# A change to a kernel

A Trainium2 kernel in raw Bass. Each change is traced through the code before it is run; then its result is given, and at the end why.

## The inputs

From the reference program:

~~~python
kernel_name = 'mk_xattn_ffn_d1_seqx_r4_aff8f9'
~~~

The reference program's inputs, by name, type and shape:

~~~text
x: float32 [4, 512, 512]
ctx_1024: float32 [4, 512, 256]
fside_BxSx2_0: float32 [4, 512, 2]
L0_xattn_Wq: float32 [512, 512]
L0_xattn_Wkv: float32 [256, 1024]
L0_xattn_Wout: float32 [512, 512]
L0_xattn_bout: float32 [512]
L0_ffn_w_fc: float32 [2048, 512]
L0_ffn_w_proj: float32 [512, 2048]
~~~

## The kernel

This version passes the check below. Parts that the changes do not touch are left out, as marked.

~~~python
import math
from contextlib import ExitStack
import concourse.bass as bass
from concourse import mybir
F32 = mybir.dt.float32
BF16 = mybir.dt.bfloat16
F16 = mybir.dt.float16
ACT = mybir.ActivationFunctionType
ALU = mybir.AluOpType
AX = mybir.AxisListType
P = 128
BATCH, SEQ, DIM, CTX = 4, 512, 512, 256
# ... lines 13 to 16 left out
CHUNKS = SEQ // P
KX, KC = DIM // P, CTX // P
KF = FFN // P
GH = 4
HG = HEADS // GH
GROUPS = BATCH * HG
GW = GH * HEAD
# ... lines 24 to 33 left out
TURN = 4
class At:
    def __init__(self, turn, k):
        self.turn, self.k = turn, k
        self.looped = not isinstance(turn, int)
        self.n = turn * TURN + k
        self.quad = turn + k // TURN
    def back(self, by):
        return At(self.turn, self.k - by)
    def within(self, count):
        return self.looped or 0 <= self.k < count
# ... lines 45 to 47 left out
    def slot(self, m):
        return self.k % m
def run_steps(eng, count, later, head, step):
    for s in range(head):
        step(At(0, s))
    turns = (count - head) // TURN
    with eng.Fori(0, turns) as turn:
        for u in range(TURN):
            step(At(turn, head + u))
    for s in range(head + turns * TURN, count + later):
        step(At(0, s))
def need(eng, semaphore, value):
    if not isinstance(value, int) or value > 0:
        eng.wait_ge(semaphore, value)
def need_apart(eng, semaphore, value, over):
    if not isinstance(value, int) or value > 0:
        eng.wait_ge(semaphore, value).then_inc(over, 1)
# ... lines 65 to 69 left out
    def sem(name):
        return stack.enter_context(nc.semaphore(f"{stage}_{name}"))
    return sb, pb, sem
def project(nc, x, ctx, pos, wq, wkv, w_fc, w_proj, ident, spare, v_all, gammas, limits, q_parts, k_parts):
    with ExitStack() as stack:
        sb, pb, sem = allocators(nc, stack, "project")
# ... lines 76 to 108 left out
        banks = pb("banks", [P, 8, DIM], F32)
        xT_bank, ctxT_bank, v_bank = banks[:, 0], banks[:, 1, 0:CTX], banks[:, 2]
        in_bank = [banks[:, 3], banks[:, 4]]
        turned_bank = [banks[:, 5], banks[:, 6]]
# ... lines 113 to 137 left out
        waited = sem("waited")
        block = stack.enter_context(nc.Block())
        @block.sync
        def _(sp):
# ... lines 142 to 144 left out
            def load_ctx(at):
                need(sp, ctx_turned, at.n - TURN + 1)
                sp.dma_start(ctx_sb[:, at.slot(TURN)], ctx_rows[at.n]).then_inc(ctx_loaded[at.slot(TURN)], 16)
            def load_x(at):
                need(sp, xn_ready, at.n - TURN + 1)
                sp.dma_start(x_sb[:, at.slot(TURN)], x_rows[at.n]).then_inc(x_loaded[at.slot(TURN)], 16)
            def load_piece(at):
                i = at.slot(TURN)
                need(sp, piece_summed, (at.n - TURN + 1) * 2)
                sp.dma_start(ffn_piece[:, i, 0], w_fc.rearrange("(o p) d -> o p d", p=P)[at.n]
                             ).then_inc(piece_loaded[i], 16)
                sp.dma_start(ffn_piece[:, i, 1],
                             w_proj.rearrange("(o p) d -> o p d", p=P)[at.quad, :, i * DIM:(i + 1) * DIM]
                             ).then_inc(piece_loaded[i], 16)
            load_ctx(At(0, 0))
            sp.dma_start(wk_raw, wkv_rows[:, :, 0:DIM]).then_inc(w_loaded["wk"], 16)
            load_x(At(0, 0))
            sp.dma_start(wv_sb[:], wkv_rows[:, :, DIM:2 * DIM]).then_inc(w_loaded["wv"], 16)
            sp.dma_start(w_raw, wq.rearrange("(k p) n -> p k n", p=P)).then_inc(w_loaded["wq"], 16)
            sp.dma_start(pos_sb[:], pos.rearrange("b (c p) a -> p (b c) a", p=P)).then_inc(w_loaded["pos"], 16)
            def store(at):
                pair = at.slot(4) // 2
                for s, where in ((0, k_parts), (1, q_parts)):
                    view = where.rearrange("(b k g) t e c -> b g t e k c", b=BATCH, k=KX)
                    sp.wait_ge(second_done[s], at.n + 1)
                    sp.wait_ge(third_done[s], at.n + 1)
                    for part in range(PARTS):
                        for g in range(2):
                            sp.dma_start(view[at.quad, g, part, :, :, pair * 2 * P:(pair + 1) * 2 * P],
                                         parts[g * GW:(g + 1) * GW, pair, s, part]).then_inc(parts_stored[pair], 16)
            def step(at):
# ... lines 176 to 182 left out
            run_steps(sp, TILES, 6, 8, step)
            for pair in range(2):
                sp.wait_ge(parts_stored[pair], PAIR_STORES * BATCH + START)
        @block.tensor
        def _(pe):
            def turn_inputs(at):
                r = at.slot(2)
                pe.wait_ge(ctx_loaded[at.slot(TURN)], at.quad * 16 + 16)
                need(pe, ctxT_saved, at.n)
                for k in range(KC):
                    mm = nc.tensor.transpose(ctxT_bank[:, k * P:(k + 1) * P],
                                             ctx_sb[:, at.slot(TURN), k * P:(k + 1) * P], ident[:])
                mm.then_inc(ctx_turned, 1)
                pe.wait_ge(xn_ready, at.n + 1)
                need(pe, xT_saved, at.n)
                for k in range(KX):
                    mm = nc.tensor.transpose(xT_bank[:, k * P:(k + 1) * P], xn[:, r, k * P:(k + 1) * P], ident[:])
                mm.then_inc(x_turned, 1)
            def product(out, lhs, rhs, blocks, done):
                for k in range(blocks):
                    mm = nc.tensor.matmul(out, lhs[:, k * P:(k + 1) * P], rhs[:, k, :],
                                          start=(k == 0), stop=(k == blocks - 1))
                mm.then_inc(done, 1)
# ... lines 206 to 216 left out
            def turn_rotated(at):
                for s in range(2):
                    pe.wait_ge(summed[s], at.n + 1)
                    need(pe, rest_done[s], at.n)
                    for k in range(KX):
                        mm = nc.tensor.transpose(turned_bank[s][:, k * P:(k + 1) * P],
                                                 rotated[s][:, k * P:(k + 1) * P], ident[:])
                    mm.then_inc(turned[s], 1)
            pe.wait_ge(w_ordered, 2)
            pe.wait_ge(w_loaded["wv"], 16)
            def step(at):
# ... lines 228 to 235 left out
            run_steps(pe, TILES, 4, 5, step)
# ... lines 237 to 240 left out
        def _(dve):
# ... lines 242 to 285 left out
            def statistics(at):
                r = at.slot(2)
                dve.wait_ge(x_loaded[at.slot(TURN)], at.quad * 16 + 16)
                dve.bn_stats(stats[:, r], x_sb[:, at.slot(TURN)]).then_inc(stats_done, 1)
                need_apart(dve, stats_done, at.n + 1, waited)
                need_apart(dve, xn_ready, at.n - 1, waited)
# ... lines 292 to 298 left out
            def rope_products(at, s):
                table = lambda t, w: t.unsqueeze(1).unsqueeze(3).to_broadcast([P, HG, w, GH])
# ... lines 301 to 303 left out
                view = lambda t: t.rearrange("p (g d h) -> p g d h", g=HG, h=GH)
                pairs = lambda t, r: t.rearrange("p (g a r h) -> p g a r h", g=HG, r=2, h=GH)[:, :, :, r]
# ... lines 306 to 324 left out
            def step(at):
# ... lines 326 to 336 left out
            run_steps(dve, TILES, 4, 5, step)
            weigh_ffn()
        @block.scalar
        def _(act):
# ... lines 341 to 343 left out
            def order_weights():
                order = lambda t, k: t.rearrange("p k (g h d) -> p (k g) d h", h=GH, d=HEAD)
                plain = lambda t: t.rearrange("p k (g d h) -> p (k g) d h", h=GH, d=HEAD)
                act.wait_ge(w_loaded["wk"], 16)
                nc.scalar.copy(plain(wk_sb[:]), order(wk_raw, KC)).then_inc(w_ordered, 1)
                act.wait_ge(w_loaded["wq"], 16)
                nc.scalar.copy(plain(wq_sb[:]), order(w_raw, KX)).then_inc(w_ordered, 1)
            def save_inputs(at):
# ... lines 352 to 354 left out
                nc.scalar.copy(ctxT[:, r], ctxT_bank).then_inc(ctxT_saved, 1)
                act.wait_ge(x_turned, at.n + 1)
                need(act, projected[1], at.n - 1)
                nc.scalar.copy(xT[:, r], xT_bank).then_inc(xT_saved, 1)
            def save_v(at):
                need_apart(act, v_projected, at.n + 1, waited)
                out = v_all[:].rearrange("p (b g) c e -> p b c g e", b=BATCH)[:, at.quad, at.slot(CHUNKS)]
                nc.scalar.copy(out, v_bank.rearrange("p (g e) -> p g e", g=HG)).then_inc(v_saved, 1)
            def first_two(at, s):
                pair = at.slot(4) // 2
                need(act, parts_stored[pair], at.quad * PAIR_STORES + START)
                act.wait_ge(turned[s], at.n + 1)
                nc.scalar.copy(part_now(at, s, 0), turned_bank[s].rearrange("p (k c) -> p k c", k=KX)
                               ).then_inc(first_done[s], 1)
                act.wait_ge(rest_done[s], at.n + 1)
                nc.scalar.copy(part_now(at, s, 1), rest[s][:].rearrange("p (k c) -> p k c", k=KX)
                               ).then_inc(second_done[s], 1)
            def sum_pieces(at):
                act.wait_ge(piece_loaded[at.slot(TURN)], at.quad * 32 + 32)
                for w in range(2):
                    nc.scalar.activation(ffn_abs[:, w], ffn_piece[:, at.slot(TURN), w], ACT.Abs,
                                         accum_out=abs_sums[:, w, at.n:at.n + 1] if not at.looped else
                                         abs_sums[:, w, bass.ds(at.n, 1)]).then_inc(piece_summed, 1)
            order_weights()
            act.wait_ge(angles_ready, 1)
            nc.scalar.activation(sine[:].rearrange("p t a -> p (t a)"), angle[:].rearrange("p t a f -> p (t a f)"),
                                 ACT.Sin).then_inc(sines_ready, 1)
            nc.scalar.activation(cosine[:].rearrange("p t a r -> p (t a) r"),
                                 shifted[:].unsqueeze(2).to_broadcast([P, TILES * ANGLES, 2]),
                                 ACT.Sin).then_inc(sines_ready, 1)
            def step(at):
                if at.back(2).within(TILES):
                    save_inputs(at.back(2))
                if at.back(4).within(TILES):
                    first_two(at.back(4), 0)
                if at.back(3).within(TILES):
                    save_v(at.back(3))
                if at.back(4).within(TILES):
                    first_two(at.back(4), 1)
                if at.back(4).within(TILES):
                    sum_pieces(at.back(4))
            run_steps(act, TILES, 4, 5, step)
        @block.gpsimd
        def _(pool):
            def spread(at):
                r = at.slot(2)
                need_apart(pool, stats_ready, at.n + 1, waited)
                need_apart(pool, xn_ready, at.n - 1, waited)
                pool.tensor_scalar(rstd[:, r, 0:1], moments[:, r, 1:2], LN_EPS, None, ALU.add).then_inc(power_ready, 1)
                pool.wait_ge(power_ready, at.n + 2)
                pool.tensor_tensor(rstd[:, r, 1:2], rstd[:, r, 0:1], half_power[:], ALU.pow).then_inc(rstd_ready, 1)
            def sum_products(at, s):
                pool.wait_ge(multiplied[s], at.n + 1)
                need(pool, turned[s], at.n)
                pool.tensor_tensor(rotated[s][:], straight[s][:], crossed[s][:], ALU.add).then_inc(summed[s], 1)
            def last_part(at, s):
                half = at.slot(2)
                now = lambda part: parts[:, at.slot(4) // 2, s, part, :, half * P:(half + 1) * P]
                pool.wait_ge(second_done[s], at.n + 1)
                pool.tensor_tensor(now(2), rest[s][:].rearrange("p (k c) -> p k c", k=KX), now(1),
                                   ALU.subtract).then_inc(third_done[s], 1)
            pool.memset(half_power[:], -0.5).then_inc(power_ready, 1)
            pool.memset(ones[:], 1.0).then_inc(ones_ready, 1)
            for pair in range(2):
                pool.sem_inc(parts_stored[pair], START)
            def step(at):
                if at.within(TILES):
                    spread(at)
                if at.back(3).within(TILES):
                    sum_products(at.back(3), 0)
                if at.back(4).within(TILES):
                    last_part(at.back(4), 0)
                    last_part(at.back(4), 1)
                if at.back(3).within(TILES):
                    sum_products(at.back(3), 1)
            run_steps(pool, TILES, 4, 5, step)
def attend(nc, w_fc, w_proj, identb, ident16, limits, v_all, q_parts, k_parts, o_all, wT):
    with ExitStack() as stack:
        sb, pb, sem = allocators(nc, stack, "attend")
        q_stack = sb("q_stack", [P, TURN, GH, SEQ], BF16)
        k_stack = sb("k_stack", [P, TURN, GH, SEQ], BF16)
        probs = sb("probs", [P, CHUNKS, GH, SEQ], F32)
        v_ones = sb("v_ones", [P, 2, CHUNKS, GH, 2 * HEAD], F32)
        maxima = sb("maxima", [P, 2, GH * CHUNKS], F32)
        neg_max = sb("neg_max", [P, 2, GH * CHUNKS], F32)
        max_parts = sb("max_parts", [P, 2, 2 * GH * CHUNKS], BF16)
        max_rows = sb("max_rows", [2 * GH * CHUNKS, 2, P], BF16)
        raw = sb("raw", [P, 2, DIM], F32)
        below = sb("below", [P, DIM], F16)
        ternary = sb("ternary", [P, 2, DIM], F16)
# ... lines 445 to 452 stand in the diff
        ones_ready, v_staged = sem("ones_ready"), sem("v_staged")
        scores_ready, scores_read = sem("scores_ready"), sem("scores_read")
        neg_ready, high_ready, split_ready = sem("neg_ready"), sem("high_ready"), sem("split_ready")
# ... lines 456 to 470 stand in the diff
        def _(sp):
            def load_stacks(at):
                slot = at.slot(TURN)
                need(sp, st_ready, (at.n - TURN + 1) * 16)
                for stack_sb, where, runs in (
                    (q_stack, q_parts, ((0, 0, 3), (3, 0, 2), (5, 0, 1))),
                    (k_stack, k_parts, ((0, 1, 1), (1, 0, 1), (2, 0, 1), (3, 0, 3))),
                ):
                    src = where[at.n].rearrange("t (d h) c -> (t d) (h c)", h=GH)
                    for to, part, count in runs:
                        sp.dma_start(
                            stack_sb[to * HEAD:(to + count) * HEAD, slot].rearrange("p h c -> p (h c)"),
# ... lines 483 to 489 stand in the diff
                ).then_inc(max_loaded[at.slot(TURN)], 16)
            def load_weight(at):
                half = at.slot(TURN) // 2
                need(sp, ternary_ready, at.n - 1)
                if at.slot(2) == 0:
                    sp.dma_start(raw[:, 0], w_fc.rearrange("(i h p) d -> h i p d", h=2, p=P)[half, at.quad]
                                 ).then_inc(raw_loaded[0], 16)
                else:
                    sp.dma_start(raw[:, 1].rearrange("p (r c) -> p r c", r=2),
                                 w_proj.rearrange("(h r p) (i c) -> h i p r c", h=2, p=P, c=2 * P)[half, at.quad]
                                 ).then_inc(raw_loaded[1], 16)
            def step(at):
                if at.within(GROUPS):
                    load_stacks(at)
                    load_weight(at)
                if at.back(2).within(GROUPS):
                    load_max(at.back(2))
            run_steps(sp, GROUPS, 3, 4, step)
        @block.tensor
        def _(pe):
            def scores(at, j):
# ... lines 511 to 519 stand in the diff
                                          q_stack[0:STACK, slot, head, c * P:(c + 1) * P],
                                          k_stack[0:STACK, slot, head, :], start=True, stop=True)
# ... lines 522 to 531 stand in the diff
                                             ternary[:, at.slot(2), i * P:(i + 1) * P], ident16[:])
                mm.then_inc(weight_turned, 1)
            def scores_turned(at, k):
                c, head, slot = k // GH, k % GH, at.slot(TURN)
                if k == 0:
# ... lines 537 to 543 stand in the diff
                pe.wait_ge(exp_done, at.n * 16 + GH * (c + 1))
                if c == 0:
                    pe.wait_ge(v_staged, at.n + 1)
                    need(pe, o_saved, at.n)
                for j in range(GH):
                    mm = nc.tensor.matmul(PV_BANK[32 * j:32 * j + 32], v_ones[:, at.slot(2), c, j, :],
                                          probs[:, c, j, :], start=(c == 0), stop=(c == CHUNKS - 1))
                mm.then_inc(pv_done, 1)
            def step(at):
                turned, before = at.back(2), at.back(3)
                for c in range(CHUNKS):
                    if turned.within(GROUPS):
                        scores_turned(turned, 4 * c)
                        scores_turned(turned, 4 * c + 1)
                    if at.within(GROUPS):
                        scores(at, 2 * c)
                    if c == 0 and before.within(GROUPS):
                        weigh_v(before, CHUNKS - 1)
                    if c > 0 and turned.within(GROUPS):
                        weigh_v(turned, c - 1)
# ... lines 564 to 598 stand in the diff
                c, head = k // GH, k % GH
                act.wait_ge(st_ready, at.n * 16 + k + 1)
                if head == 0:
                    need(act, pv_done, (at.n - 1) * CHUNKS + c + 1)
                nc.scalar.activation(probs[:, c, head, :], banks[:, ST_BANK[k]], ACT.Exp,
                                     scale=1 / math.sqrt(HEAD)).then_inc(exp_done, 1)
# ... lines 605 to 611 stand in the diff
                for k in range(16):
                    if at.back(2).within(GROUPS):
# ... lines 614 to 621 stand in the diff
            def stage_v(at):
                need(pool, pv_done, (at.n - 1) * CHUNKS)
                pool.tensor_copy(v_ones[:, at.slot(2), :, :, 0:HEAD],
# ... lines 625 to 635 stand in the diff
                pool.tensor_tensor(max_parts[:, r, half:2 * half], neg_max[:, r], max_parts[:, r, 0:half],
                                   ALU.subtract).then_inc(split_ready, 1)
            def ternarise(at):
                w = at.slot(2)
                need_apart(pool, raw_loaded[w], at.use_of_two * 16, waited)
                need_apart(pool, ternary_ready, at.n, waited)
                pool.tensor_scalar(below[:], raw[:, w], limits[:, 1, w:w + 1], None, ALU.is_lt).then_inc(cut, 1)
                need_apart(pool, weight_turned, at.n - 1, waited)
                pool.tensor_scalar(ternary[:, w], raw[:, w], limits[:, 0, w:w + 1], None, ALU.is_gt).then_inc(cut, 1)
                pool.wait_ge(cut, at.n * 2 + 2)
                pool.tensor_tensor(ternary[:, w], ternary[:, w], below[:], ALU.subtract).then_inc(ternary_ready, 1)
            pool.memset(v_ones[:], 1.0).then_inc(ones_ready, 1)
            pool.wait_ge(ones_ready, 1)
            pool.memset(k_stack[STACK:STACK + 2].bitcast(mybir.dt.uint32), 0x3F803F80).then_inc(ones_ready, 1)
            pool.wait_ge(ones_ready, 2)
            def step(at):
                if at.back(1).within(GROUPS):
                    stage_v(at.back(1))
                if at.within(GROUPS):
                    ternarise(at)
                    split_maxima(at)
            run_steps(pool, GROUPS, 2, 4, step)
def mix(nc, x, wout, bout, ident, ident16, o_all, gammas, x1, uT, row_scale):
    with ExitStack() as stack:
        sb, pb, sem = allocators(nc, stack, "mix")
        x_in = sb("x_in", [P, TURN, DIM], F32)
        o_in = sb("o_in", [P, 2, HG, P], F32)
        wout_sb = sb("wout_sb", [P, KX, DIM], F32)
        bout_sb = sb("bout_sb", [P, DIM], F32)
        x_bias = sb("x_bias", [P, 2, DIM], F32)
        inverse = sb("inverse", [P, HEADS], F32)
        attn = sb("attn", [P, 2, DIM], F32)
        attnT = sb("attnT", [P, 2, DIM], F32)
        stats = sb("stats", [P, 6], F32)
        moments = sb("moments", [P, 2, 2], F32)
        powers = sb("powers", [P, 2, 6], F32)
        gamma_128 = sb("gamma_128", [P, 1], F32)
        half_power = sb("half_power", [P, 1], F32)
        centred = sb("centred", [P, DIM], F32)
        absmax = sb("absmax", [P, 4], F32)
        u = sb("u", [P, DIM], F32)
        u_parts = sb("u_parts", [P, 2, 2, DIM], F16)
        banks = pb("banks", [P, 8, DIM], F32)
        rows_bank, attnT_bank, y_bank, uT_bank = banks[:, 0:2], banks[:, 2], banks[:, 3], banks[:, 4].bitcast(F16)
        x_in_loaded = [sem(f"x_in_loaded_{i}") for i in range(TURN)]
        o_in_loaded = [sem(f"o_in_loaded_{i}") for i in range(2)]
        wout_loaded, bout_loaded, power_set = sem("wout_loaded"), sem("bout_loaded"), sem("power_set")
        rows_ready, inverse_ready, attn_ready = sem("rows_ready"), sem("inverse_ready"), sem("attn_ready")
        attn_turned, attnT_saved, y_ready = sem("attn_turned"), sem("attnT_saved"), sem("y_ready")
        x_bias_ready, x1_ready, stats_done, stats_ready = (
            sem("x_bias_ready"), sem("x1_ready"), sem("stats_done"), sem("stats_ready"))
        spread_step, spread_ready, scale_ready = sem("spread_step"), sem("spread_ready"), sem("scale_ready")
        quant_step, u_step, u_ready, u_turned, uT_saved = (
            sem("quant_step"), sem("u_step"), sem("u_ready"), sem("u_turned"), sem("uT_saved"))
        waited = sem("waited")
        block = stack.enter_context(nc.Block())
        @block.sync
        def _(sp):
            x_rows = x.rearrange("b (c p) d -> (b c) p d", p=P)
            sp.dma_start(bout_sb[:], bout.rearrange("(a d) -> a d", a=1).to_broadcast([P, DIM])
                         ).then_inc(bout_loaded, 16)
            def load(at):
                need(sp, x_bias_ready, at.n - TURN + 1)
                sp.dma_start(x_in[:, at.slot(TURN)], x_rows[at.n]).then_inc(x_in_loaded[at.slot(TURN)], 16)
                need(sp, rows_ready, at.n - 1)
                c = at.slot(CHUNKS)
                sp.dma_start(o_in[:, at.slot(2)],
                             o_all[:].rearrange("p (b g) q -> p b g q", b=BATCH)[:, at.quad, :, c * P:(c + 1) * P]
                             ).then_inc(o_in_loaded[at.slot(2)], 16)
            load(At(0, 0))
            sp.dma_start(wout_sb[:], wout.rearrange("(k p) n -> p k n", p=P)).then_inc(wout_loaded, 16)
            for s in range(1, TURN):
                load(At(0, s))
            run_steps(sp, TILES - TURN, 0, 0, lambda at: load(at.back(-TURN)))
        @block.tensor
        def _(pe):
            def turn_sums(at):
                need(pe, attn_ready, at.n)
                pe.wait_ge(o_in_loaded[at.slot(2)], at.use_of_two * 16)
                for g in range(HG):
                    mm = nc.tensor.transpose(rows_bank[:, g // 4, g % 4 * P:(g % 4 + 1) * P],
                                             o_in[:, at.slot(2), g, :], ident[:])
                mm.then_inc(rows_ready, 1)
            def turn_attn(at):
                pe.wait_ge(attn_ready, at.n + 1)
                need(pe, attnT_saved, at.n)
                for k in range(KX):
                    mm = nc.tensor.transpose(attnT_bank[:, k * P:(k + 1) * P],
                                             attn[:, at.slot(2), k * P:(k + 1) * P], ident[:])
                mm.then_inc(attn_turned, 1)
            def project_out(at):
                pe.wait_ge(attnT_saved, at.n + 1)
                need(pe, x1_ready, at.n)
                for k in range(KX):
                    mm = nc.tensor.matmul(y_bank, attnT[:, at.slot(2), k * P:(k + 1) * P], wout_sb[:, k, :],
                                          start=(k == 0), stop=(k == KX - 1))
                mm.then_inc(y_ready, 1)
            def turn_u(at):
                pe.wait_ge(u_ready, at.n + 1)
                need(pe, uT_saved, at.n)
                for part in range(2):
                    for k in range(KX):
                        i = part * KX + k
                        mm = nc.tensor.transpose(uT_bank[:, i * P:(i + 1) * P],
                                                 u_parts[:, at.slot(2), part, k * P:(k + 1) * P], ident16[:])
                mm.then_inc(u_turned, 1)
            pe.wait_ge(wout_loaded, 16)
            def step(at):
# ... lines 744 to 751 left out
            run_steps(pe, TILES, 4, 5, step)
        @block.vector
        def _(dve):
# ... lines 755 to 763 left out
            def add_residual(at):
# ... lines 765 to 767 left out
                need_apart(dve, x1_ready, at.n + 1, waited)
                dve.bn_stats(stats[:], x1[:, at.n]).then_inc(stats_done, 1)
                need_apart(dve, stats_done, at.n + 1, waited)
                need_apart(dve, scale_ready, at.n - 1, waited)
# ... lines 772 to 798 left out
            def step(at):
# ... lines 800 to 805 left out
            run_steps(dve, TILES, 3, 5, step)
        @block.scalar
        def _(act):
            def save_attn(at):
                act.wait_ge(attn_turned, at.n + 1)
                need(act, y_ready, at.n - 1)
                nc.scalar.copy(attnT[:, at.slot(2)], attnT_bank).then_inc(attnT_saved, 1)
            def save_u(at):
                need_apart(act, u_turned, at.n + 1, waited)
                nc.scalar.copy(uT[:, at.n], uT_bank).then_inc(uT_saved, 1)
            def step(at):
# ... lines 817 to 820 left out
            run_steps(act, TILES, 4, 5, step)
        @block.gpsimd
        def _(pool):
            def add_bias(at):
                pool.wait_ge(x_in_loaded[at.slot(TURN)], at.quad * 16 + 16)
# ... lines 826 to 828 left out
            def spread(at):
# ... lines 830 to 832 left out
                def then(ins):
                    count[0] += 1
                    ins.then_inc(spread_step, 1)
                    need_apart(pool, spread_step, at.n * 6 + count[0], waited)
                need_apart(pool, stats_ready, at.n + 1, waited)
                need_apart(pool, scale_ready, at.n - 1, waited)
# ... lines 839 to 848 left out
            def step(at):
# ... lines 850 to 853 left out
            run_steps(pool, TILES, 2, 5, step)
def ffn(nc, ident16, o_all, uT, row_scale, gammas, x1, wT, out):
    with ExitStack() as stack:
        sb, pb, sem = allocators(nc, stack, "ffn")
        spare = o_all[:].rearrange("p g q -> p (g q)")
        h = spare[:, 0:2 * FFN].rearrange("p (s c) -> p s c", s=2)
        h_parts = spare[:, 2 * FFN:4 * FFN].bitcast(F16).rearrange("p (s t c) -> p s t c", s=2, t=2)
        hT = spare[:, 4 * FFN:6 * FFN].bitcast(F16).rearrange("p (s j k r) -> p s j k r", s=2, j=4, r=P)
# ... lines 862 to 871 left out
        banks = pb("banks", [P, 8, DIM], F32)
# ... lines 873 to 880 left out
        waited = sem("waited")
        block = stack.enter_context(nc.Block())
        @block.sync
        def _(sp):
            out_rows = out.rearrange("b (c p) d -> (b c) p d", p=P)
            def store(at):
                sp.wait_ge(y_ready, at.n + 1)
                sp.dma_start(out_rows[at.n], y[:, at.slot(2)]).then_inc(out_stored[at.slot(2)], 16)
            run_steps(sp, TILES, 0, 4, store)
            for i in range(2):
                sp.wait_ge(out_stored[i], 16 * TILES // 2)
        @block.tensor
        def _(pe):
            def expand(at, o):
                need(pe, h_ready, (at.n - 1) * QUARTERS + o + 1)
                for k in range(KX):
                    for part in range(2):
                        mm = nc.tensor.matmul(banks[:, o], uT[:, at.n, (part * KX + k) * P:(part * KX + k + 1) * P],
                                              fcT[:, k, o],
                                              start=(k + part == 0), stop=(k == KX - 1 and part == 1))
                mm.then_inc(fc_ready, 1)
            def turn_h(at, j):
# ... lines 903 to 905 left out
                for i in range(8):
                    first = (j % 2 * 8 + i) * P
                    mm = nc.tensor.transpose(banks[:, 4 + j % 2].bitcast(F16)[:, i * P:(i + 1) * P],
                                             h_parts[:, at.slot(2), j // 2, first:first + P], ident16[:])
                mm.then_inc(h_turned, 1)
            def contract(at):
                pe.wait_ge(hT_saved, at.n * 4 + 4)
                need(pe, y_ready, at.n - 1)
                for k in range(KF):
                    for part in range(2):
                        mm = nc.tensor.matmul(banks[:, 6 + at.slot(2)],
                                              hT[:, at.slot(2), part * 2 + k // 8, k % 8, :], projT[:, k // 2, k % 2],
                                              start=(k + part == 0), stop=(k == KF - 1 and part == 1))
                mm.then_inc(proj_ready, 1)
            def step(at):
# ... lines 921 to 930 left out
            run_steps(pe, TILES, 2, 5, step)
        @block.scalar
        def _(act):
            def activate(at, o):
                need_apart(act, fc_ready, at.n * QUARTERS + o + 1, waited)
                if o == 0:
                    need_apart(act, parts_ready, at.n - 1, waited)
                nc.scalar.activation(h[:, at.slot(2), o * DIM:(o + 1) * DIM], banks[:, o], ACT.Gelu,
                                     scale=row_scale[:, at.n]).then_inc(h_ready, 1)
            def save_turned(at, j):
                act.wait_ge(h_turned, at.n * 4 + j + 1)
                need(act, proj_ready, at.n - 1)
                nc.scalar.copy(hT[:, at.slot(2), j].rearrange("p k r -> p (k r)"),
                               banks[:, 4 + j % 2].bitcast(F16)).then_inc(hT_saved, 1)
            def step(at):
                before = at.back(2)
                for half in range(2):
                    if before.within(TILES):
                        save_turned(before, 2 * half)
                        save_turned(before, 2 * half + 1)
# ... lines 951 to 953 left out
            run_steps(act, TILES, 2, 5, step)
        @block.vector
        def _(dve):
            def statistics(at):
# ... lines 958 to 961 left out
                need_apart(dve, stats_done, at.n * QUARTERS + QUARTERS, waited)
# ... lines 963 to 988 left out
            def finish(at):
# ... lines 990 to 993 left out
                if before.looped or before.n >= 0:
                    dve.wait_ge(out_stored[r], before.use_of_two * 16)
                dve.scalar_tensor_tensor(y[:, r], banks[:, 6 + r], out_scale[:, at.slot(TURN)], x1[:, at.n],
# ... lines 997 to 999 left out
            def step(at):
# ... lines 1001 to 1005 left out
            run_steps(dve, TILES, 3, 5, step)
        @block.gpsimd
        def _(pool):
            def spread(at):
                r = at.slot(2)
                need_apart(pool, stats_ready, at.n + 1, waited)
                need_apart(pool, scale_ready, at.n - 1, waited)
# ... lines 1013 to 1019 left out
            run_steps(pool, TILES, 0, 4, spread)
def xattn_ffn(nc, x, ctx, pos, wq, wkv, wout, bout, w_fc, w_proj, out):
    q_parts = nc.dram_tensor("q_parts", [GROUPS, PARTS, GW, SEQ], BF16).ap()
    k_parts = nc.dram_tensor("k_parts", [GROUPS, PARTS, GW, SEQ], BF16).ap()
    with ExitStack() as stack:
        sb, _, sem = allocators(nc, stack, "xattn_ffn")
        ident = sb("ident", [P, P], F32)
        identh = sb("identh", [P, P], F16)
        identb = sb("identb", [P, P], BF16)
        filled = sem("filled")
        with nc.Block() as block:
            @block.gpsimd
            def _(pool):
                for n, square in enumerate((ident, identh, identb)):
# ... lines 1034 to 1037 left out
        with ExitStack() as attention:
            sb2, _, _ = allocators(nc, attention, "kept")
            o_all = sb2("o_all", [P, GROUPS, SEQ], F32)
            wT = sb2("wT", [P, GROUPS, DIM], F16)
            gammas = sb2("gammas", [P, 2], F32)
            limits = sb2("limits", [P, 2, 2], F32)
            with nc.sbuf_tensor("v_all", [P, GROUPS, CHUNKS, GW], F32) as v_all:
                project(nc, x, ctx, pos, wq, wkv, w_fc, w_proj, ident, o_all, v_all, gammas, limits, q_parts, k_parts)
                attend(nc, w_fc, w_proj, identb, identh, limits, v_all, q_parts, k_parts, o_all, wT)
            x1 = sb2("x1", [P, TILES, DIM], F32)
            uT = sb2("uT", [P, TILES, 2 * DIM], F16)
# ... lines 1049 to 1072 left out
~~~

## The check

Each version is built for the chip and then run in the instruction-level simulator with its race detector on. The run must end, and the outputs must be finite and agree with the reference within bounds. A version can fail by a data race, a semaphore race, a deadlock, NaN or inf, wrong values, a read of memory that it has not written, or a refusal by the build. The simulator fills memory that was never written with NaN and refuses most reads of bytes that still belong to an earlier tile. The race detector takes semaphore waits and drains, with what follows from them, as order. Queue order serves between TensorE's matmuls and transposes, except in the row-tile case below; on another engine it does not order a compute instruction's write after an earlier compute instruction's read, whatever the distance. It also counts as data races, when nothing orders them, two engines on one PSUM bank and 32-partition quadrant, reads included; two matmuls from different row tiles of one tiling mode into one bank and quadrant; and two Pool instructions in which different Q7 cores both read or both write the same 16 partitions, the cores being counted from each operand's start partition. A wait on an engine's compute instruction covers its earlier compute instructions. Most reads of SBUF or PSUM bytes last written under another tensor's name are refused, padding included.

## Change 1, to the kernel above

~~~diff
--- before.py
+++ after.py
@@ -445,8 +445,13 @@
         banks = pb("banks", [P, 8, SEQ], F32)
         score_slot = [banks[:, 0:2], banks[:, 2:4]]
         PV_BANK = banks[:, 7]
-        ST_BANK = [4 + k % 3 for k in range(14)] + [5, 6]
+        HALFWAY = 8
+        RING = [4 + i % 3 for i in range(15)] + [5, 6]
+        TURN_BANK = RING[HALFWAY]
+        ST_BANK = RING[:HALFWAY] + RING[HALFWAY + 1:]
         ST_BEFORE = [max(j for j in range(k - 16, k) if ST_BANK[j % 16] == ST_BANK[k]) for k in range(16)]
+        BEFORE_TURN = max(k for k in range(HALFWAY) if ST_BANK[k] == TURN_BANK)
+        AFTER_TURN = min(k for k in range(HALFWAY, 16) if ST_BANK[k] == TURN_BANK)
         STACK_LOADS = 16 * 7
         stacks_loaded = [sem(f"stacks_loaded_{i}") for i in range(TURN)]
         max_loaded = [sem(f"max_loaded_{i}") for i in range(TURN)]
@@ -456,15 +461,11 @@
         st_ready, exp_done = sem("st_ready"), sem("exp_done")
         pv_done, o_saved = sem("pv_done"), sem("o_saved")
         raw_loaded = [sem(f"raw_loaded_{i}") for i in range(2)]
-        cut, ternary_ready, weight_turned, weight_saved = (
-            sem("cut"), sem("ternary_ready"), sem("weight_turned"), sem("weight_saved"))
-        weight_bank = score_slot[0][:, 1, 0:DIM // 2].bitcast(F16)
-        def score_use(at, j):
-            if at.looped or at.n > 0:
-                return at.n * 9 - 1 + j + (j >= 3)
-            return j
-        def turn_use(at):
-            return at.n * 9 + 11 - (3 if not at.looped and at.n == GROUPS - 1 else 0)
+        cut, ternary_ready = sem("cut"), sem("ternary_ready")
+        max_turned, max_saved, weight_turned, weight_saved = (
+            sem("max_turned"), sem("max_saved"), sem("weight_turned"), sem("weight_saved"))
+        max_bank = banks[0:2 * GH * CHUNKS, TURN_BANK, 0:P // 2].bitcast(BF16)
+        weight_bank = banks[:, TURN_BANK, P // 2:P // 2 + DIM // 2].bitcast(F16)
         waited = sem("waited")
         block = stack.enter_context(nc.Block())
         @block.sync
@@ -483,7 +484,7 @@
                             src[part * HEAD:(part + count) * HEAD],
                         ).then_inc(stacks_loaded[slot], 16)
             def load_max(at):
-                sp.wait_ge(scores_read, turn_use(at) + 1)
+                sp.wait_ge(max_saved, at.n + 1)
                 sp.dma_start(
                     q_stack[STACK:STACK + 2, at.slot(TURN)].rearrange("p h (c q) -> p (h c) q", c=CHUNKS),
                     max_rows[:, at.slot(2)],
@@ -511,9 +512,7 @@
                 head, slot = j // 2, at.slot(TURN)
                 if j == 0:
                     pe.wait_ge(stacks_loaded[slot], at.quad * STACK_LOADS + STACK_LOADS)
-                need(pe, scores_read, score_use(at, j) - (2 if j == 3 and (at.looped or at.n > 0) else 1))
-                if j == 4:
-                    need(pe, weight_saved, at.n)
+                need(pe, scores_read, at.n * 2 * GH + j - 1)
                 for i in range(2):
                     c = j % 2 * 2 + i
                     mm = nc.tensor.matmul(score_slot[j % 2][:, i],
@@ -522,10 +521,9 @@
                 mm.then_inc(scores_ready, 1)
             def turn_max(at):
                 pe.wait_ge(split_ready, at.n + 1)
-                need(pe, scores_read, turn_use(at))
-                out = score_slot[0][0:2 * GH * CHUNKS, 0, 0:P // 2].bitcast(BF16)
-                nc.tensor.transpose(out, max_parts[:, at.slot(2)], identb[:]).then_inc(scores_ready, 1)
-            def turn_weight(at):
+                if at.looped or at.n > 0:
+                    pe.wait_ge(exp_done, (at.n - 1) * 16 + BEFORE_TURN + 1)
+                nc.tensor.transpose(max_bank, max_parts[:, at.slot(2)], identb[:]).then_inc(max_turned, 1)
                 pe.wait_ge(ternary_ready, at.n + 1)
                 for i in range(4):
                     mm = nc.tensor.transpose(weight_bank[:, i * P:(i + 1) * P],
@@ -537,7 +535,12 @@
                     if not at.looped:
                         pe.wait_ge(ones_ready, 2)
                     pe.wait_ge(max_loaded[slot], at.quad * 16 + 16)
-                need(pe, exp_done, at.n * 16 + ST_BEFORE[k] + 1)
+                if k != AFTER_TURN:
+                    need(pe, exp_done, at.n * 16 + ST_BEFORE[k] + 1)
+                elif at.looped or at.n < GROUPS - 1:
+                    pe.wait_ge(weight_saved, at.n + 2)
+                else:
+                    pe.wait_ge(exp_done, at.n * 16 + BEFORE_TURN + 1)
                 nc.tensor.matmul(banks[:, ST_BANK[k]], k_stack[0:STACK + 2, slot, head, c * P:(c + 1) * P],
                                  q_stack[0:STACK + 2, slot, head, :], start=True, stop=True).then_inc(st_ready, 1)
             def weigh_v(at, c):
@@ -564,35 +567,24 @@
                     if turned.within(GROUPS):
                         scores_turned(turned, 4 * c + 2)
                         scores_turned(turned, 4 * c + 3)
+                    if at.within(GROUPS):
+                        scores(at, 2 * c + 1)
                     if c == 1 and at.back(1).within(GROUPS):
                         turn_max(at.back(1))
-                        turn_weight(at.back(1))
-                    if at.within(GROUPS):
-                        scores(at, 2 * c + 1)
             run_steps(pe, GROUPS, 3, 4, step)
         @block.vector
         def _(dve):
             def row_maxima(at, j):
-                dve.wait_ge(scores_ready, score_use(at, j) + 1)
+                dve.wait_ge(scores_ready, at.n * 2 * GH + j + 1)
                 if j == 0:
                     need(dve, split_ready, at.n - 1)
                 dve.tensor_reduce(maxima[:, at.slot(2), 2 * j:2 * j + 2], score_slot[j % 2],
                                   AX.X, ALU.max).then_inc(scores_read, 1)
-            def save_turned(at):
-                dve.wait_ge(scores_ready, turn_use(at) + 1)
-                last = at.back(2)
-                if last.looped or last.n >= 0:
-                    dve.wait_ge(max_loaded[last.slot(TURN)], last.quad * 16 + 16)
-                dve.tensor_copy(max_rows[:, at.slot(2)],
-                                score_slot[0][0:2 * GH * CHUNKS, 0, 0:P // 2].bitcast(BF16)
-                                ).then_inc(scores_read, 1)
             def step(at):
                 for j in range(2 * GH):
-                    if j == 3 and at.back(1).within(GROUPS):
-                        save_turned(at.back(1))
                     if at.within(GROUPS):
                         row_maxima(at, j)
-            run_steps(dve, GROUPS, 3, 4, step)
+            run_steps(dve, GROUPS, 0, 4, step)
         @block.scalar
         def _(act):
             def exponentials(at, k):
@@ -605,7 +597,12 @@
             def save_sums(at):
                 need_apart(act, pv_done, (at.n + 1) * CHUNKS, waited)
                 nc.scalar.copy(o_all[:, at.n], PV_BANK).then_inc(o_saved, 1)
-            def save_weight(at):
+            def save_turned(at):
+                act.wait_ge(max_turned, at.n + 1)
+                last = at.back(2)
+                if last.looped or last.n >= 0:
+                    act.wait_ge(max_loaded[last.slot(TURN)], last.quad * 16 + 16)
+                nc.scalar.copy(max_rows[:, at.slot(2)], max_bank).then_inc(max_saved, 1)
                 need_apart(act, weight_turned, at.n + 1, waited)
                 nc.scalar.copy(wT[:, at.n], weight_bank).then_inc(weight_saved, 1)
             def step(at):
@@ -614,8 +611,8 @@
                         exponentials(at.back(2), k)
                     if k == 1 and at.back(3).within(GROUPS):
                         save_sums(at.back(3))
-                    if k == 6 and at.back(1).within(GROUPS):
-                        save_weight(at.back(1))
+                    if k == HALFWAY - 1 and at.back(1).within(GROUPS):
+                        save_turned(at.back(1))
             run_steps(act, GROUPS, 3, 4, step)
         @block.gpsimd
         def _(pool):
@@ -625,11 +622,11 @@
                                  v_all[:, at.n].rearrange("p c (h d) -> p c h d", h=GH)).then_inc(v_staged, 1)
             def split_maxima(at):
                 r, half = at.slot(2), GH * CHUNKS
-                need_apart(pool, scores_read, score_use(at, 7) + 1, waited)
+                need_apart(pool, scores_read, (at.n + 1) * 2 * GH, waited)
                 pool.tensor_scalar(neg_max[:, r], maxima[:, r], -1.0, None, ALU.mult).then_inc(neg_ready, 1)
                 need_apart(pool, neg_ready, at.n + 1, waited)
                 if at.looped or at.n >= 2:
-                    need_apart(pool, scores_ready, turn_use(at.back(2)) + 1, waited)
+                    need_apart(pool, max_turned, at.n - 1, waited)
                 pool.tensor_scalar(max_parts[:, r, 0:half], neg_max[:, r], 1.0, None, ALU.mult
                                    ).then_inc(high_ready, 1)
                 pool.wait_ge(high_ready, at.n + 1)
~~~

### Trace

1. The diff, in order.
- Bank tables: `RING`, `TURN_BANK`, `ST_BANK`, `BEFORE_TURN` and `AFTER_TURN` reassign PSUM banks 4 to 6.
- Semaphores: `max_turned` and `max_saved` are new. `score_use` and `turn_use` go. `max_bank` and `weight_bank` both move into `TURN_BANK`.
- SP: `load_max` waits on `max_saved`.
- PE `scores`: new `scores_read` count, and the `weight_saved` wait at j == 4 goes.
- PE `turn_max`: waits on `exp_done`, increments `max_turned`, then runs the weight transposes.
- PE `scores_turned`: special wait at `AFTER_TURN`. The turns move behind `scores(at, 3)`.
- DVE: loses `save_turned`, and its steps run with `later` 0.
- ACT: `save_turned` copies both results at k == 7.
- Pool: `split_maxima` waits on new counts.

2. Bank tables. `RING` is 4,5,6,4,5,6,4,5,6,4,5,6,4,5,6,5,6, seventeen entries. Entry 8 is 6, so `TURN_BANK` = 6. `ST_BANK` = 4,5,6,4,5,6,4,5,4,5,6,4,5,6,5,6, sixteen entries. `BEFORE_TURN` = 5 and `AFTER_TURN` = 10. `ST_BEFORE` = -5,-2,-1,0,1,2,3,4,6,7,5,8,9,10,12,13. All indices are legal.

3. Layout in bank 6. `max_bank` covers partitions 0 to 31, fp32 columns 0 to 63, which is 128 bf16. `weight_bank` covers partitions 0 to 127, columns 64 to 319, which is 512 fp16. The bytes are disjoint and fit in 2 KiB. The two share bank 6 and quadrant 0. These 2-byte transposes accumulate nothing, so flags cleared between them lose no sum.

4. Score slots. Is `at.n * 2 * GH + j - 1` the right count? Slot j % 2 was last used by use n*8+j-2, and the read that frees it brings `scores_read` to n*8+j-1. For n=0, j=2 that is 1; for n=1, j=0 it is 7; for n=5, j=3 it is 42. DVE waits for n*8+j+1 and PE increments once per use. With the turns out of banks 0 to 3, dropping the `weight_saved` wait at j == 4 exposes nothing there. The counts agree.

5. Entry to the turn. `turn_max(m)` is issued in step m+1, after `scores_turned(m-1, 7)`. Bank 6 was last written by k = 5 of group m-1. The wait is `exp_done` >= (m-1)*16+6, exactly that exponential. For m=3 it is 38. For m=0 no earlier turned score exists in this stage. The entry is ordered.

6. Inside the turn. PE issues `nc.tensor.transpose(max_bank, ...).then_inc(max_turned, 1)`, then `pe.wait_ge(ternary_ready, at.n + 1)`, then four transposes into `weight_bank`. ACT issues `act.wait_ge(max_turned, at.n + 1)` and then `nc.scalar.copy(max_rows[:, at.slot(2)], max_bank)`. Does anything keep the weight transposes away from that copy? At m=0, `max_turned` = 1 releases ACT to read bank 6, quadrant 0. PE needs only `ternary_ready` >= 1 to write bank 6, quadrants 0 to 3. `ternary_ready` comes from Pool's `ternarise`, which Pool issues before `split_maxima` of the same group and which waits for nothing of ACT's save. PE never waits on `max_saved` between the two transposes.

7. Could the reverse order hold, with the copy waiting for the weights? The wait for `weight_turned` is `need_apart(act, weight_turned, at.n + 1, waited)`, placed after the max copy. The copy's own waits are `max_turned` and, from m=2, `max_loaded` of group m-2, which SP issued on `max_saved` >= m-1. Neither covers the weight transposes of m. For middle m=10, ACT waits `max_turned` >= 11 and PE waits `ternary_ready` >= 11; the last, m=31, has 32 and 32. The pair is unordered for every group. The Trainium skill on PSUM says a TensorE write and a ScalarE read on one bank and quadrant collide even at disjoint columns. This is a bank conflict.

8. Exit from the turn. In groups 0 to 30, `scores_turned(n, 10)` waits `weight_saved` >= n+2, which is the save of group n+1, turned in the same step. For n=31 it waits `exp_done` >= 31*16+6 = 502, matching `ST_BEFORE[10]` = 5. Those writes are ordered. Group 0 remains: its turn is in step 1 and its first use of bank 6 is `scores_turned(0, 2)` in step 2. There the value is 0*16-1+1 = 0, so `need` emits no wait. The earlier k = 0 waits `max_loaded`, whose DMA followed `max_saved` >= 1. That covers ACT's max copy and not the later weight copy. So `nc.scalar.copy(wT[:, 0], weight_bank)` is also unordered against this matmul. For n=1, `exp_done` >= 16 includes exponentials issued after ACT's saves of group 1, so later groups are covered.

9. `max_rows` and `max_parts`. Is a slot overwritten while its DMA reads? ACT waits `max_loaded` of m-2 before the copy, 16 per use of the TURN slot. Pool overwrites `max_parts` slot r after `max_turned` >= n-1, the transpose of n-2. `split_maxima` waits `scores_read` >= (n+1)*8 for `maxima`. All are closed.

10. Progress. ACT reaches `save_turned(m)` after exponential 7 of m-1, and PE issues the turn after that score, needing only exponential 5. PE's k = 10 then needs `weight_saved`, and ACT needs no later score to give it. SP issues `load_max(m-2)` in step m. DVE runs 32 steps with no turned work left. No cycle appears.

11. Weighing. The conflict of step 7 is missing an ordering in all 32 groups, and its first instance is met at the first turn. The hole of step 8 is a second fault, in group 0 only. Values may still come out right in a given schedule, but the detector counts unordered engines on one bank and quadrant. The forecast is a data race: ACT reading `max_bank` against PE writing `weight_bank` in bank 6.

Verdict before the run: it fails with a data race (chance of passing: 4 in 100).

### Result

The version failed with a data race.

~~~text
PsumBankConflict: PSUM bank conflict (core 0): Activation READ(attend_banks) and the earlier PE WRITE(attend_banks) both use PSUM bank 6, partitions 0-31, and nothing orders them: the earlier instruction is PE instruction #382 and engine Activation is only synchronized with PE instructions through #378.
Prior Instruction I-2126 :  PE Matmult out=[dt.float16@attend_banks_set+6656:[[8192, 128], [1, 128]]] in=[dt.float16@xattn_ffn_identh_set:[[128, 128], [1, 128]], dt.float16@attend_ternary_set+384:[[1024, 128], [1, 128]]] start_tensor_calc=True stop_tensor_calc=True is_transpose=True tile_size=(128, 128) tile_position=(0, 0)  update:S[attend_weight_turned]++1
Current Instruction I-3278 : ACT TensorCopy wait:S[attend_max_turned]>=1 out=[dt.bfloat16@attend_max_rows_set:[[256, 32], [1, 128]]] in=[dt.bfloat16@attend_banks_set+6144:[[8192, 32], [1, 128]]]  update:S[attend_max_saved]++1
~~~

## Trying a fix

Steps 6 and 7 found this: the ACT copy of `max_bank`, waiting only on `max_turned` >= 1, meets the PE transpose of `ternary` into `weight_bank`, bank 6, partitions 0-31; PE is known through #378, not #382. Step 8's group 0 hole, the weight copy against `scores_turned(0, 2)`, is mended too.

~~~diff
--- before.py
+++ after.py
@@ -535,4 +535,5 @@
                     if not at.looped:
                         pe.wait_ge(ones_ready, 2)
+                        pe.wait_ge(weight_saved, at.n + 1)
                     pe.wait_ge(max_loaded[slot], at.quad * 16 + 16)
                 if k != AFTER_TURN:
@@ -599,10 +600,9 @@
                 nc.scalar.copy(o_all[:, at.n], PV_BANK).then_inc(o_saved, 1)
             def save_turned(at):
-                act.wait_ge(max_turned, at.n + 1)
+                need_apart(act, weight_turned, at.n + 1, waited)
                 last = at.back(2)
                 if last.looped or last.n >= 0:
                     act.wait_ge(max_loaded[last.slot(TURN)], last.quad * 16 + 16)
                 nc.scalar.copy(max_rows[:, at.slot(2)], max_bank).then_inc(max_saved, 1)
-                need_apart(act, weight_turned, at.n + 1, waited)
                 nc.scalar.copy(wT[:, at.n], weight_bank).then_inc(weight_saved, 1)
             def step(at):
~~~

`weight_turned` follows all five transposes, so both ACT copies run after PE leaves bank 6. PE waits on no save between the transposes, so no cycle arises. In group 0 PE now waits for `weight_saved` >= 1 before its first turned score; groups 1, 30 and 31 get counts already due from the preceding step. The remaining risk is an ordering that the removed score-bank waits supplied elsewhere, though the recounted slots look covered. Chance of passing: 86 in 100.

The patched version passed the check.

The pass bears out the order that `need_apart(act, weight_turned, at.n + 1, waited)` gives ahead of both copies; the patched version was not run on a chip. The patch cures the fault and gives up the overlap of the max copy with the weight transposes. The added `weight_saved` wait was not tested alone. It is redundant in groups 1, 30 and 31, and in group 0 it could stand at k = 2, the first use of bank 6.

## Why change 1 failed

The rule that decides is in the check's text and in the Trainium skill on PSUM: two engines conflict on one bank and quadrant when nothing orders them, whatever columns they touch. Before the change the max result was in bank 0 and the weights in bank 1, so releasing DVE, which then made the max copy, after the max transpose was safe. On a chip an overlap raises `PSUM_COLLISION` and can corrupt the read, so harm is possible there.

The trace in hindsight. Step 6 decided it, with step 7 ruling out the reverse order; the reported pair is the one named, in group 0. Step 10 has one false phrase: "needing only exponential 5". `turn_max` also waits for `split_ready` and, before the weight transposes, `ternary_ready`, each at `at.n + 1`. Those waits hang on scores and loads of group m, issued in step m, so the finding of no cycle stands. Recounted and right: the bank tables, `ST_BEFORE`, 38 for m=3, 502 for n=31 and the column ranges.

Step 8's second fault, k = 2 of group 0 against the copy of `weight_bank`, is closed in the patched version by `pe.wait_ge(weight_saved, at.n + 1)` at k = 0. The message does not name that pair, and no run showed it by itself.

To carry over. When results that one engine writes and another reads are moved into one PSUM bank, check that each read is ordered against every write into that bank and quadrant, not just the write of its own columns: either the reader also waits for the other write, or that write waits for the read. Check separately the first group, where a computed wait value of 0 emits no wait.
